# A change to a kernel

A Trainium2 kernel in raw Bass. Each change is traced through the code before it is run; then its result is given, and at the end why.

## The inputs

From the reference program:

~~~python
kernel_name = 'mk_prb_d1_jaxref_r4_a8c214'
_drawn_inputs = setup_inputs
def setup_inputs(seed: int=0):
    np.random.seed(seed)
    _w = jnp.asarray
    def _L0_attn_setup():
        import jax, jax.numpy as jnp
        import numpy as np
        LAMBDA_0 = 1.0
        EPS = 1e-06
        key = jax.random.key(seed)
        ks = jax.random.split(key, 5)
        B, T, D, H = (4, 512, 256, 128)
        x = jax.random.normal(ks[0], (B, T, D), dtype=jnp.float32)
        Wq = jax.random.normal(ks[1], (H, D), dtype=jnp.float32) * D ** (-0.5)
        Wk = jax.random.normal(ks[2], (H, D), dtype=jnp.float32) * D ** (-0.5)
        Wv = jax.random.normal(ks[3], (H, D), dtype=jnp.float32) * D ** (-0.5)
        Wo = jax.random.normal(ks[4], (D, H), dtype=jnp.float32) * H ** (-0.5)
        bq = jnp.zeros((H,), jnp.float32)
        bk = jnp.zeros((H,), jnp.float32)
        bv = jnp.zeros((H,), jnp.float32)
        bo = jnp.zeros((D,), jnp.float32)
        return {'x': x, 'Wq': Wq, 'bq': bq, 'Wk': Wk, 'bk': bk, 'Wv': Wv, 'bv': bv, 'Wo': Wo, 'bo': bo}
    _L0_attn_in = _L0_attn_setup()
    def _L0_ffn_setup():
        import jax, jax.numpy as jnp
        import numpy as np
        IN_DIM = 256
        OUT_DIM = 256
        NUM_EXPERTS = 8
        TOP_K = 2
        key = jax.random.key(seed)
        ks = jax.random.split(key, 5)
        s = 1.0 / np.sqrt(IN_DIM)
        x = jax.random.normal(ks[0], (4, 512, IN_DIM), dtype=jnp.float32)
        Wg = jax.random.uniform(ks[1], (IN_DIM, NUM_EXPERTS), jnp.float32, -s, s)
        bg = jnp.zeros((NUM_EXPERTS,), jnp.float32)
        We = jax.random.uniform(ks[2], (NUM_EXPERTS, OUT_DIM, IN_DIM), jnp.float32, -s, s)
        be = jax.random.uniform(ks[3], (NUM_EXPERTS, OUT_DIM), jnp.float32, -s, s)
        return {'x': x, 'Wg': Wg, 'bg': bg, 'We': We, 'be': be}
    _L0_ffn_in = _L0_ffn_setup()
    _d = {'L0_attn_x': _L0_attn_in['x'], 'L0_attn_Wq': _L0_attn_in['Wq'], 'L0_attn_bq': _L0_attn_in['bq'], 'L0_attn_Wk': _L0_attn_in['Wk'], 'L0_attn_bk': _L0_attn_in['bk'], 'L0_attn_Wv': _L0_attn_in['Wv'], 'L0_attn_bv': _L0_attn_in['bv'], 'L0_attn_Wo': _L0_attn_in['Wo'], 'L0_attn_bo': _L0_attn_in['bo'], 'L0_ffn_Wg': _L0_ffn_in['Wg'], 'L0_ffn_bg': _L0_ffn_in['bg'], 'L0_ffn_We': _L0_ffn_in['We'], 'L0_ffn_be': _L0_ffn_in['be']}
    _x0 = _d['L0_attn_x']
    _d['L0_attn_x'] = jax.random.normal(jax.random.fold_in(jax.random.key(seed), 1), (4, 2048, 256), dtype=_x0.dtype)
    del _x0
    return _d
def setup_inputs(seed=0):
    import zlib
    import numpy as np
    out = dict(_drawn_inputs(seed))
    spreads = {'L0_attn_bq': (0.0, 0.1),
     'L0_attn_bk': (0.0, 0.1),
     'L0_attn_bv': (0.0, 0.1),
     'L0_attn_bo': (0.0, 2.0),
     'L0_ffn_bg': (0.0, 2.0)}
    factors = {'L0_ffn_Wg': 8.0, 'L0_ffn_We': 8.0, 'L0_ffn_be': 191.986}
    for name, (base, spread) in spreads.items():
        noise = np.random.default_rng([zlib.crc32(name.encode()), seed]).standard_normal(out[name].shape)
        drawn = base * np.exp(spread * noise) if base else spread * noise
        out[name] = jnp.asarray(drawn.astype(out[name].dtype))
    for name, factor in factors.items():
        out[name] = (out[name] * factor).astype(out[name].dtype)
    return out
~~~

## The kernel

This version passes the check below. Parts that the changes do not touch are left out, as marked.

~~~python
from contextlib import ExitStack
import concourse.bass as bass
from concourse import mybir
F32 = mybir.dt.float32
F32R = mybir.dt.float32r
I32 = mybir.dt.int32
BF16 = mybir.dt.bfloat16
F16 = mybir.dt.float16
ALU = mybir.AluOpType
ACT = mybir.ActivationFunctionType
AX = mybir.AxisListType.X
P = 128
LN_EPS = 1e-5
NORM_EPS = 1e-6
BLK = 32
# ... lines 16 to 44 left out
        for engine, time in takers(job):
# ... lines 46 to 50 left out
    def __init__(self):
        self.n, self.at = 0, {}
    def add(self, key):
        self.n += 1
        self.at[key] = self.n
class Steps:
    def __init__(self, eng, sem):
        self.eng, self.sem, self.base, self.n = eng, sem, 0, 0
    def done(self, ins):
        ins.then_inc(self.sem, 1)
        self.n += 1
    def wait(self, but=0):
        self.eng.wait_ge(self.sem, self.base + (self.n - but))
    def loop(self, i, per):
        self.start = self.base + self.n
        self.base, self.n = self.start + i * per, 0
    def end(self, rounds, per):
        assert self.n == per, (self.n, per)
        self.base, self.n = self.start + rounds * per, 0
def build(nc, x, wqkvg, bias_row, we, be_bo, wo, out):
    B, T, D = x.shape
    H = wo.shape[0]
    E = be_bo.shape[0] - 1
    DC = D // P
    K = T // P
    NP = B * K
    N = B * T
    NQ = 3 * H + E
    HALF = P // 2
    NJ = HALF // BLK
    RANKS = 2
    QK = 4
    NQR = K // QK
    QT_TILES = QK * B
    CAP = N + P
# ... lines 86 to 96 stand in the diff
    ys_v = [t[0:N, :].rearrange("(b k p) d -> k p b d", p=P, b=B) for t in ys]
    rows = [nc.dram_tensor(f"rows{r}", [E * CAP + SPARE * P, ROW], F32, kind="Internal").ap() for r in range(RANKS)]
    v_dram = nc.dram_tensor("v_dram", [K, P, B, H], F32, kind="Internal").ap()
    CLASSES = (1, 6, K - 1)
    grades = [newton_scales(1.0 + P * k) for k in CLASSES]
    start64, scales64 = newton_scales(1.0 + HALF)
    NIT64 = len(scales64) - 1
    GROWS = B * 3 * (E + 1)
    X16 = 64.0
    NS = 8
    HALVES = 2
    def chunk_of(s, n):
        return (s + 1, s + NS)[n] if s < NS - 1 else (0, K - 1)[n]
    def pair_of(s):
        return 2 * s, 2 * s + 1
    slot_of = {chunk_of(s, n): (s, n) for s in range(NS) for n in range(2)}
    def first_of(s):
        return 0 if chunk_of(s, 0) else 1
    def grade_of(k):
        return next(c for c, most in enumerate(CLASSES) if k <= most)
    def scales_of(s, n):
        if n == HALVES:
            return scales64
        return grades[grade_of(chunk_of(s, n))][1] if chunk_of(s, n) else [1.0]
    def nit_of(s, n):
        return len(scales_of(s, n)) - 1
    def low_of(s, n):
        return nit_of(s, n) - (1 if n == HALVES else 2)
    def plan_of(s):
        plan = []
        for n in range(3):
            for it in range(nit_of(s, n)):
                kind = "low" if it < low_of(s, n) - 1 else "both" if it == low_of(s, n) - 1 else "whole"
                plan += [(n, "T", it, kind), (n, "X", it, "last" if it == nit_of(s, n) - 1 else kind)]
            if n == HALVES:
                plan += [(n, "F", 0, "")] + [(n, "V", part, "") for part in range(4)]
# ... lines 133 to 165 left out
    for i, (s, n, step, it) in enumerate(turns):
# ... lines 167 to 175 left out
        elif last:
            dve_at.add((s, n, "D", 0))
# ... lines 178 to 194 left out
            dve_at.add((s, n, "H", it))
        for q in range(NS):
            if packed[q] == i:
                act_at.add((q, HALVES, "R", 0))
                dve_at.add((q, HALVES, "I", 0))
                pool_at.add((q, HALVES, "S", 0))
                pool_at.add((q, HALVES, "L", 0))
    assert B == 4 and D == 2 * H and H == P and K == 2 * NS
    assert NJ == RANKS and NQR == 4 and N // P + E == 2 * PAIRS and 2 * SPARE == QT_TILES
    with ExitStack() as ctx:
        def sem(name):
            return ctx.enter_context(nc.semaphore(name))
        def sb_in(stack):
            return lambda name, shape, dt=F32: stack.enter_context(nc.sbuf_tensor(name, shape, dt))
        def ps_in(stack):
            return lambda name, shape: stack.enter_context(nc.psum_tensor(name, shape, F32))
        sb = sb_in(ctx)
        GR = sb("GR", [P, NP, 2 * P])
        QT = sb("QT", [P, NP, P])
        sdot = sb("sdot", [P, NP])
        RDall = sb("RDall", [P, NP])
        ident = sb("ident", [P, P])
        gates = sb("gates", [P, NP, E + 1])
        with ExitStack() as s0:
            ring0 = sb_in(s0)("ring0", [P, QT_TILES, D + 4])
        wo_hi = sb("wo_hi", [P, D], F32R)
        wo_lo = sb("wo_lo", [P, D], F32R)
        bebo4 = sb("bebo4", [GROWS, B, D], F32R)
        g_parts = sb("g_parts", [P, NP, 3, E + 1])
        wo_land = sb("wo_land", [P, D])
        be_land = sb("be_land", [GROWS, D])
        be_lo = sb("be_lo", [GROWS, D])
        be_hi = sb("be_hi", [GROWS, D], F32R)
        mask_hi = sb("mask_hi", [P, B])
        mask_lo = sb("mask_lo", [P, B])
# ... lines 230 to 235 stand in the diff
            chosen_w = sb("chosen_w", [P, NP // 2, E])
            place = sb("place", [P, NQR, RANKS, QT_TILES], I32)
            tail_place = sb("tail_place", [P, RANKS, E], I32)
            total = sb("total", [P, RANKS, E])
            token = sb("token", [P, NP], I32)
            spare_id = sb("spare_id", [P, QT_TILES], I32)
            lane = sb("lane", [P, 1])
            upto = sb("upto", [P, E, E])
            tiles_a = sb("tiles_a", [P, RANKS, E])
            tiles_b = sb("tiles_b", [P, RANKS, E])
            cum = sb("cum", [P, RANKS, E])
            cum_in = sb("cum_in", [P, RANKS, E, E])
            past = sb("past", [P, RANKS, E])
            skip = sb("skip", [P, RANKS, E])
            found = sb("found", [P, 2 * RANKS])
            table = sb("table", [P, 2 * RANKS], I32)
            twoI = sb("twoI", [P, P])
            firstI = [sb(f"firstI{c}", [P, P]) for c in range(len(CLASSES))]
            firstI64 = sb("firstI64", [P, P])
            deltaI = sb("deltaI", [P, P])
            ident16 = sb("ident16", [P, P], F16)
            before_me = sb("before_me", [P, P], BF16)
            ones = sb("ones", [P, P], BF16)
            with ExitStack() as s1:
                sb = sb_in(s1)
                ps = ps_in(s1)
                ring = [ring0, sb("ring1", [P, QT_TILES, D + 4]), ring2]
                qx = [sb(f"qx{i}", [P, B, DC, P]) for i in range(2)]
                wq = sb("wq", [P, DC, NQ])
                bias_bc = sb("bias_bc", [P, NQ])
                mean = sb("mean", [P, NP])
                rstd = sb("rstd", [P, NP])
                shift = sb("shift", [P, NP])
                qkv0 = sb("qkv0", [P, B, NQ])
                ksq = sb("ksq", [P, B, H], BF16)
# ... lines 271 to 296 left out
                region_lane = sb("region_lane", [P, E])
                taken = sb("taken", [P, RANKS, E])
                taken_new = sb("taken_new", [P, RANKS, E])
                taken16 = sb("taken16", [P, RANKS, E], BF16)
                tx = [ps(f"tx{i}", [P, B, P]) for i in range(2)]
                tu = [ps(f"tu{i}", [P, B, P]) for i in range(2)]
                qb = [ps(f"qb{i}", [P, 512]) for i in range(2)]
                psS = ps("psS", [P, B, P])
                psC = ps("psC", [P, RANKS, QT_TILES, E])
            with ExitStack() as s2f:
                sb = sb_in(s2f)
                X = [sb(f"X{i}", [P, B, P]) for i in range(NS)]
                sb("gap_f", [P, 64 + 2 * NS * P])
                Vn = [sb(f"Vn{i}", [P, B, P]) for i in range(NS)]
            with ExitStack() as s2:
                sb = sb_in(s2)
                ps = ps_in(s2)
                Xr = [sb(f"Xr{i}", [P, 2, B, P], F16)[:, 0] for i in range(NS)]
                sb("gap", [P, 64])
                Sr = [sb(f"Sr{i}", [P, B, P], F16) for i in range(NS)]
                Vr = [sb(f"Vr{i}", [P, 2, B, P], F16)[:, 0] for i in range(NS)]
                Sl = [sb(f"Sl{i}", [P, B, P], F16) for i in range(NS)]
                Fst = [t[0:HALF].rearrange("r b (h c) -> r (b h) c", h=2).rearrange("r (h b) c -> r h b c", h=2)
                       for t in Vn]
                bank = [ps(f"bank{i}", [P, B, P]) for i in range(8)]
                pA = [bank[i] for i in (0, 1, 4, 5, 6, 2, 3, 7)]
                pA2 = [t[:].rearrange("p b n -> p (b n)") for t in pA]
            ring2_flat = ring2[:].rearrange("p a n -> p (a n)")
            Sst = [ring2_flat[:, s * B * P:(s + 1) * B * P].rearrange("p (b n) -> p b n", b=B) for s in range(NS)]
            with ExitStack() as s3b:
                sb = sb_in(s3b)
                work = sb("work", [P, BLK, BLK])
                prod = sb("prod", [P, BLK, BLK])
                below = sb("below", [P, BLK, BLK])
                RD = sb("RD", [P, BLK])
# ... lines 332 to 338 stand in the diff
                pP = ps("pP", [P, B, 2 * P])
                pU = ps("pU", [P, B, 2 * P])
                pYb = ps("pYb", [P, BLK // 2, P])
                pWork = pP[:].rearrange("p b n -> p (b n)").rearrange("p (c r) -> p c r", c=BLK)
                pXs = [pYb[:, 4 * i:4 * i + 4, :].rearrange("p (t c) m -> p t c m", c=DC) for i in range(2)]
                pYs = [pYb[:, 8 + 4 * i:12 + 4 * i, :].rearrange("p (t c) m -> p t (c m)", c=DC) for i in range(2)]
            with ExitStack() as s3c:
                pYa = ps_in(s3c)("pYa", [P, BLK // 2, P])
        with ExitStack() as s4:
            sb = sb_in(s4)
            ps = ps_in(s4)
            Wst = [sb(f"Wst{i}", [P, B, P]) for i in range(2)]
            WT = sb("WT", [P, B, P])
            gst = sb("gst", [P, P])
            gT = sb("gT", [P, P], F32R)
            Vs = sb("Vs", [P, B, H])
            SD = sb("SD", [P, NP])
            upper = sb("upper", [P, P])
            PTm = sb("PTm", [P, B, P])
            MT = sb("MT", [P, B, H])
            O_hi = sb("O_hi", [P, B, P], F32R)
            O_lo = sb("O_lo", [P, B, P], F32R)
            xin = [sb(f"xin{i}", [P, B, D]) for i in range(2)]
            yin = [[sb(f"yin{r}_{i}", [P, B, D]) for i in range(2)] for r in range(RANKS)]
            obuf = [sb(f"obuf{i}", [P, B, D]) for i in range(2)]
            pWT = ps("pWT", [P, B, P])
            pPT = ps("pPT", [P, B, P])
            pOT = ps("pOT", [P, B, P])
            pM = ps("pM", [P, B, H])
            pOut = ps("pOut", [P, B, D])
            pG = ps("pG", [P, 512])
            pW = ps("pW", [P, B, P])
        weights_loaded = sem("weights_loaded")
        we_loaded = sem("we_loaded")
        consts_ready = sem("consts_ready")
        pool_step = sem("pool_step")
        dve_step = sem("dve_step")
        x_loaded = [sem(f"x_loaded{i}") for i in range(5)]
        var_ready = sem("var_ready")
        std_ready = sem("std_ready")
        rstd_ready = sem("rstd_ready")
        xn_ready = sem("xn_ready")
        xT_full = sem("xT_full")
        xT_kept = sem("xT_kept")
        uq_full = sem("uq_full")
        uq_kept = sem("uq_kept")
        qb_full = [sem(f"qb_full{i}") for i in range(2)]
        qkv_ready = sem("qkv_ready")
        squares_done = sem("squares_done")
        norm_ready = sem("norm_ready")
        u_ready = sem("u_ready")
        v_stored = [sem(f"v_stored{i}") for i in range(2)]
        gram_done = sem("gram_done")
        prefix_kept = sem("prefix_kept")
        second_ready = sem("second_ready")
        exp_ready = sem("exp_ready")
        chosen_ready = sem("chosen_ready")
        weight_ready = sem("weight_ready")
        taken_ready = sem("taken_ready")
        count_full = sem("count_full")
        place_ready = sem("place_ready")
        tail_ready = sem("tail_ready")
        labelled = sem("labelled")
# ... lines 402 to 411 left out
        xs_loaded = [sem(f"xs_loaded{i}") for i in range(SLOTS)]
        ys_sent = [sem(f"ys_sent{i}") for i in range(SLOTS)]
# ... lines 414 to 422 left out
        y_full = sem("y_full")
# ... lines 424 to 443 left out
        pt_full = sem("pt_full")
        pt_masked = sem("pt_masked")
        ot_full = sem("ot_full")
        ot_high = sem("ot_high")
        ot_ready = sem("ot_ready")
        m_full = sem("m_full")
        m_zeroed = sem("m_zeroed")
        m_kept = sem("m_kept")
        out_full = sem("out_full")
        in_loaded = [sem(f"in_loaded{i}") for i in range(2)]
        v_loaded = sem("v_loaded")
        in_summed = sem("in_summed")
        out_kept = sem("out_kept")
        out_ready = sem("out_ready")
        out_stored = [sem(f"out_stored{i}") for i in range(2)]
        block = ctx.enter_context(nc.Block())
        def within(g, n):
            return not isinstance(g, int) or g < n
        def grp(k):
            return bass.ds(k * B, B)
        CONSTS1 = 14
        CONSTS = 17
        def quarter(q):
            return slice(q * QT_TILES, (q + 1) * QT_TILES)
        def ring_of(k):
            return ring[k // QK % 3][:, k % QK * B:(k % QK + 1) * B, 2:2 + D]
        def columns(r):
            return slice(2 * r, 2 * r + ROW)
        def x_of(r):
            return slice(2, 2 + D) if r == 0 else slice(0, D)
        def id_of(r):
            return slice(0, 1) if r == 0 else slice(D + 1, D + 2)
        def gate_of(r):
            return slice(1, 2) if r == 0 else slice(D, D + 1)
        SENT = 16 * RANKS * B
# ... lines 479 to 484 stand in the diff
        spare_base = N
        @block.sync
        def _(sp):
            def load_x(k):
                if k >= 12:
                    sp.wait_ge(rows_out[k - 12], SENT)
                sp.dma_start(ring_of(k), x_v[k]).then_inc(x_loaded[load_group(k)[0]], 16)
            def store_v(k):
                sp.wait_ge(qkv_ready, (k + 1) * B)
                sp.dma_start(v_dram[k], qkv[k % 2][:, :, 2 * H:3 * H]).then_inc(v_stored[k % 2], 16)
            load_x(0)
            sp.dma_start(wq[:], wqkvg.rearrange("(c p) n -> p c n", p=P)).then_inc(weights_loaded, 16)
            sp.dma_start(bias_bc[:], bias_row.partition_broadcast(P)).then_inc(weights_loaded, 16)
            for k in range(1, 12):
                load_x(k)
            sp.dma_start(we_sb[:], we.rearrange("(c p) n -> p c n", p=P)).then_inc(we_loaded, 16)
            for k in range(K):
                store_v(k)
                if k + 6 >= 12 and k + 6 < K:
                    load_x(k + 6)
            sp.wait_ge(spare_ready, 1)
            for r in range(RANKS):
                sp.dma_start(rows[r][E * CAP:E * CAP + SPARE * P, :].rearrange("(u p) n -> p u n", p=P),
                             spare[:, SPARE:2 * SPARE, columns(r)]).then_inc(spare_out, 16)
            for k in range(2 * QK):
                sp.wait_ge(rows_out[k], 2 * SENT)
            sp.dma_start(wo_land[:], wo).then_inc(out_weights_loaded, 16)
            for n in range(B * 3):
                sp.dma_start(be_land[(E + 1) * n:(E + 1) * (n + 1), :], be_bo).then_inc(out_weights_loaded, 16)
            sp.wait_ge(tail_out, 16 * RANKS * E)
            sp.wait_ge(spare_out, 16 * RANKS)
            sp.wait_ge(table_ready, 1)
            sp.wait_ge(by_dve, dve_at.n)
            sp.wait_ge(by_act, act_at.n)
            for n in range(RANKS * PAIRS):
                r, slot = n // PAIRS, n % SLOTS
                if n >= SLOTS:
                    sp.wait_ge(ys_sent[slot], n // SLOTS * 32)
                for t in range(2):
# ... lines 524 to 530 stand in the diff
                    sp.wait_ge(blocks_gathered, 2 * NJ)
                if 0 <= k < K:
                    sp.dma_start(GR[:, grp(k), 0:P], v_dram[k]).then_inc(v_loaded, 16)
            def load_x_again(k, par):
                sp.dma_start(xin[par][:], x_v[k]).then_inc(in_loaded[par], 16)
            def load_ys(k, par):
                for r in range(RANKS):
                    sp.dma_start(yin[r][par][:], ys_v[r][k]).then_inc(in_loaded[par], 16)
            def store_out(k, par):
                sp.wait_ge(out_ready, k + 1)
                sp.dma_start(out_v[k], obuf[par][:]).then_inc(out_stored[par], 16)
# ... lines 542 to 548 stand in the diff
            for k in range(K):
                par = k % 2
                store_out(k, par)
                if k + 2 < K:
                    load_ys(k + 2, par)
                    load_x_again(k + 2, par)
            for par in range(2):
                sp.wait_ge(out_stored[par], 16 * (K // 2))
        @block.gpsimd
        def _(pool):
            gp = nc.gpsimd
            st = Steps(pool, pool_step)
            st.done(gp.memset(ident[:], 0.0))
            st.wait()
            gp.affine_select(out=ident[:], in_=ident[:], compare_op=ALU.not_equal, fill=1.0, base=0,
                            pattern=[[-1, P]], channel_multiplier=1).then_inc(consts_ready, 1)
            st.done(gp.iota(region_int[:], pattern=[[CAP, E]], base=0, channel_multiplier=0))
            st.done(gp.iota(lane_int[:], pattern=[[0, 1]], base=0, channel_multiplier=1))
            for e in range(E):
                gp.memset(rev[:, e:e + 1], float(E - e))
            gp.memset(taken[:], 0.0)
            gp.memset(taken16[:], 0.0).then_inc(consts_ready, 1)
            st.done(gp.memset(ones[:], 1.0))
            st.done(gp.memset(before_me[:], 1.0))
            st.done(gp.memset(upto[:], 1.0))
            st.wait()
            gp.affine_select(out=before_me[:], in_=before_me[:], compare_op=ALU.is_gt, fill=0.0, base=0,
                            pattern=[[1, P]], channel_multiplier=-1).then_inc(consts_ready, 1)
            gp.affine_select(out=upto[:], in_=upto[:], compare_op=ALU.is_ge, fill=0.0, base=0,
                            pattern=[[1, E], [-1, E]], channel_multiplier=0).then_inc(consts_ready, 1)
            st.done(gp.tensor_copy(region[:], region_int[:]))
            st.done(gp.tensor_copy(lane[:], lane_int[:]))
            st.wait()
            gp.tensor_tensor(region_lane[:], region[:], lane[:].broadcast_to([P, E]), ALU.add).then_inc(consts_ready, 1)
            pool.wait_ge(consts_ready, 5)
            gp.tensor_copy(GR[:, 0:B, 0:P], ident[:].unsqueeze(1).broadcast_to([P, B, P])).then_inc(consts_ready, 1)
# ... lines 585 to 597 left out
            def label(q):
# ... lines 599 to 602 left out
                gp.tensor_copy(rows_q[:, :, 0:D + 4:D + 3].bitcast(I32),
                              token[:, quarter(q)].unsqueeze(2).broadcast_to([P, QT_TILES, 2])).then_inc(labelled, 1)
                pool.wait_ge(weight_ready, q + 1)
                gp.tensor_copy(rows_q[:, :, 1:D + 3:D + 1], weight[:, quarter(q), :]).then_inc(labelled, 1)
# ... lines 607 to 647 left out
            def send_tails():
# ... lines 649 to 652 left out
                gp.tensor_copy(spare[:, :, 0:D + 4:D + 3].bitcast(I32),
# ... lines 654 to 712 left out
                    for k in range(2 * QK):
                        pool.wait_ge(rows_out[k], 2 * SENT)
                    pool.wait_ge(tail_out, 16 * RANKS * E)
                    pool.wait_ge(spare_out, 16 * RANKS)
                    gp.memset(ring2_flat[:, 0:NS * B * P], 0.0).then_inc(sst_clear, 1)
            pool.wait_ge(by_dve, dve_at.n)
            pool.wait_ge(by_act, act_at.n)
            for k in range(2 * QK):
                pool.wait_ge(rows_out[k], 2 * SENT)
            st.done(gp.memset(mask_hi[:], 1.0))
            st.done(gp.memset(mask_lo[:], 1.0))
            st.wait()
            for mask, lo, hi in ((mask_hi, 0, 2), (mask_lo, 2, 3)):
                step = 3 * (E + 1)
                st.done(gp.affine_select(out=mask[:], in_=mask[:], compare_op=ALU.is_ge, fill=0.0,
                                                base=-lo * (E + 1), pattern=[[-step, B]], channel_multiplier=1))
                st.wait()
                gp.affine_select(out=mask[:], in_=mask[:], compare_op=ALU.is_ge, fill=0.0,
                                        base=hi * (E + 1) - 1, pattern=[[step, B]], channel_multiplier=-1)\
                    .then_inc(consts_ready, 1)
            st.done(gp.memset(below[:], 1.0))
            st.wait()
            gp.affine_select(out=below[:], in_=below[:], compare_op=ALU.is_gt, fill=0.0, base=0,
                            pattern=[[1, BLK], [-1, BLK]], channel_multiplier=0).then_inc(consts3, 1)
            def send_back(n):
                r, slot = n // PAIRS, n % SLOTS
                for t in range(2):
                    pool.wait_ge(ys_ready, 2 * n + t + 1)
                    gp.indirect_dma_start(
                        ys[r], bass.IndirectOffsetOnAxis(ap=xs[slot][:, t, id_of(r)].bitcast(I32), axis=0),
                        xs[slot][:, t, x_of(r)], None).then_inc(ys_sent[slot], 16)
            for j in range(NJ):
                if j:
                    pool.wait_ge(panel_full, j * K)
                for par in range(2):
# ... lines 748 to 754 stand in the diff
            st.done(gp.memset(gst[:], 0.0))
            st.wait()
            gp.affine_select(out=upper[:], in_=upper[:], compare_op=ALU.is_ge, fill=0.0, base=0,
                                    pattern=[[1, P]], channel_multiplier=-1).then_inc(consts_ready, 1)
            def stage_gates(k):
                if not (isinstance(k, int) and k == 0):
                    pool.wait_ge(gt_full, k)
                gp.tensor_copy(gst[:, 0:GROWS].rearrange("p (b f) -> p b f", b=B),
                                      g_parts[:, grp(k)].rearrange("p b a e -> p b (a e)")).then_inc(gates_staged, 1)
            def add_in(k, par, i):
                pool.wait_ge(in_loaded[par], i * 48 + 48)
                gp.tensor_tensor(xin[par][:], xin[par][:], yin[0][par][:], ALU.add).then_inc(in_summed, 1)
            pool.wait_ge(gates_split, 1)
            stage_gates(0)
            pool.wait_ge(gates_staged, 1)
            for k in range(K - 2):
                par = k % 2
                stage_gates(k + 1)
                add_in(k, par, k // 2)
                pool.wait_ge(gates_staged, k + 2)
                pool.wait_ge(in_summed, k + 1)
            stage_gates(K - 1)
            for k in (K - 2, K - 1):
                add_in(k, k % 2, K // 2 - 1)
        @block.scalar
        def _(act):
            def copy(o, i, scale=1.0):
                return nc.scalar.activation(o, i, ACT.Copy, scale=scale)
            def sqrt_var(g):
                act.wait_ge(var_ready, g + 1)
                nc.scalar.activation(std[g % 2][:], veps[g % 2][:], ACT.Sqrt).then_inc(std_ready, 1)
            def normalise(g):
                act.wait_ge(rstd_ready, g + 1)
                xt = ring_of(g)
                for t in range(B):
# ... lines 790 to 851 left out
            for i, (s, n, step, it) in enumerate(turns):
# ... lines 853 to 855 left out
                if step == "T" and it == low - 1 and n == 0:
                    act.wait_ge(product, product_at.at[s, n, step, it])
                    copy(Sr[s][:], GR[:, grp(chunk_of(s, 1)), 0:P]).then_inc(by_act, 1)
                if step == "X" and it < nit - 1:
                    x = Xr if it < low - 1 else X
                    scale = scales_of(s, n)[it + 1] * (0.5 / X16 if it == low - 1 else 1.0)
                    copy(x[s][:], pA[s][:], scale).then_inc(by_act, 1)
                    if it == nit - 2:
                        act.wait_ge(by_act, act_at.at[s, n, "E", it])
                        copy(Sl[s][:], X[s][:], X16).then_inc(by_act, 1)
                elif step == "X" and n == HALVES:
                    act.wait_ge(by_dve, dve_at.at[s, n, "D", 0])
                    copy(X[s][0:HALF, :, HALF:P], X[s][HALF:P, :, HALF:P]).then_inc(by_act, 1)
                elif step == "AU":
                    copy(Vn[s][:], pA[s][:]).then_inc(by_act, 1)
                elif step == "G":
                    copy(GR[:, grp(chunk_of(s, n)), 0:P], pA[s][:]).then_inc(by_act, 1)
                elif step == "TR":
                    copy(GR[:, grp(chunk_of(s, n)), P:2 * P], pA[s][:]).then_inc(by_act, 1)
                elif step == "F":
                    copy(Vn[s][0:HALF].rearrange("p b n -> p (b n)"), pA2[s][0:HALF]).then_inc(by_act, 1)
                for q in range(NS):
                    if packed[q] == i:
                        act.wait_ge(by_pool, pool_at.at[q, HALVES, "C", 0])
                        pack_blocks(q, Sr[q])
                if i == CHOOSE_OTHER:
                    second_weight(NQR - 1)
            def keep_xs(n):
                act.wait_ge(xsT_full, n + 1)
                if n >= 2:
                    act.wait_ge(ys_full, n - 1)
                copy(xsT[n % 2][:], pXs[n % 2]).then_inc(xsT_kept, 1)
            def weigh(n):
                r, slot = n // PAIRS, n % SLOTS
                act.wait_ge(ys_full, n + 1)
# ... lines 891 to 899 stand in the diff
                    break
                act.wait_ge(yt_ready, 2 * j * K + 4)
                def keep_panel(g):
                    act.wait_ge(panel_full, g + (j * K + 1))
                    copy(GR[:, grp(g), BLK * (j + 1):2 * P], pP[:, :, BLK * (j + 1):2 * P]).then_inc(panel_kept, 1)
                def stage_yt(g, par):
                    for h in range(2):
                        copy(YT[par][y_rows(j, h), :, y_rows(j, h)], YTs[y_rows(j, h), grp(g), :]).then_inc(yt_ready, 1)
                with act.Fori(0, K // 2 - 1) as i:
                    for par in range(2):
                        keep_panel(i * 2 + par)
                        stage_yt(i * 2 + par + 2, par)
                keep_panel(K - 2)
                keep_panel(K - 1)
            act.wait_ge(yt_ready, 2 * (NJ - 1) * K + 4)
            def stage_yt4(k, par):
                for h in range(2):
                    rows64 = y_rows(NJ - 1, h)
                    copy(YT[par][rows64, :, rows64], YTs[rows64, grp(k), :]).then_inc(yt_ready, 1)
            def keep_w(k, par, done):
                act.wait_ge(w_full, k + 1)
                if done is not None:
                    act.wait_ge(m_full, done)
                copy(Wst[par][:], pW[:]).then_inc(w_staged, 1)
            def keep_wt(k):
                act.wait_ge(wt_full, k + 1)
                copy(WT[:], pWT[:]).then_inc(wt_ready, 1)
            def keep_ot(k):
                act.wait_ge(ot_full, k + 1)
                if not (isinstance(k, int) and k == 0):
                    act.wait_ge(out_full, k)
                copy(O_hi[:], pOT[:]).then_inc(ot_high, 1)
            def keep_m(k):
                act.wait_ge(m_full, k + 1)
                copy(MT[:], pM[:]).then_inc(m_kept, 1)
# ... lines 935 to 964 left out
        def _(dve):
# ... lines 966 to 976 left out
            def join_stats(g):
# ... lines 978 to 984 left out
                st.done(v.scalar_tensor_tensor(veps[g % 2][:], msum[:, :, 1], 1.0 / D, mdiff[:], ALU.mult, ALU.add))
# ... lines 986 to 1130 left out
            def make_table():
# ... lines 1132 to 1149 left out
                v.tensor_scalar(table[:, RANKS:2 * RANKS], found[:, RANKS:2 * RANKS], float(D), None, ALU.mult)
# ... lines 1151 to 1236 left out
            for j in range(NJ):
                dve.wait_ge(blocks_gathered, 2 * j + 1)
                v.tensor_copy(work[:, 0:BLK // 2], pWork[:, 0:BLK // 2])
                dve.wait_ge(blocks_gathered, 2 * j + 2)
                v.tensor_copy(work[:, BLK // 2:BLK], pWork[:, BLK // 2:BLK]).then_inc(blocks_copied, 1)
                dve.wait_ge(blocks_copied, j + 1)
                for c in range(BLK):
                    r = BLK - 1 - c
# ... lines 1245 to 1250 left out
                    st.done(v.tensor_tensor(prod[:, 0:r], work[:, c:c + 1, :].broadcast_to([P, r, BLK]),
                                            work[:, c + 1:BLK, c:c + 1].broadcast_to([P, r, BLK]), ALU.mult))
                    st.wait()
                    st.done(v.scalar_tensor_tensor(work[:, c + 1:BLK], prod[:, 0:r], RD[:, c:c + 1],
                                                   work[:, c + 1:BLK], ALU.mult, ALU.subtract, reverse1=True))
# ... lines 1256 to 1258 left out
                v.memset(work[:].rearrange("p a b -> p (a b)")[:, 0:BLK * BLK:BLK + 1], 1.0)\
                    .then_inc(blocks_factored, 1)
                for part, (c0, c1) in enumerate(Y_PARTS):
                    dve.wait_ge(y_full, len(Y_PARTS) * j + part + 1)
                    rd = int(part == 0)
                    for h in range(2):
                        if rd:
                            v.tensor_copy(RDall[y_rows(j, h)], pYa[0:BLK, 0, h * HALF:(h + 1) * HALF])
                        ins = v.tensor_copy(YTs[y_rows(j, h), :, c0:c1].rearrange("c p i -> c i p"),
                                            pYa[0:BLK, rd:rd + c1 - c0, h * HALF:(h + 1) * HALF])
                    ins.then_inc(y_kept, 1)
                dve.wait_ge(y_kept, len(Y_PARTS) * (j + 1))
# ... lines 1271 to 1275 left out
                if j == 0:
# ... lines 1277 to 1279 left out
                    def make_lt(g, par):
# ... lines 1281 to 1283 left out
                        for h in range(2):
                            rows, cols = y_rows(j, h), y_rows(j + 1, h)
                            v.tensor_tensor(LT[par][rows, :, cols], GR[rows, grp(g), cols],
                                            RDall[rows, grp(g)].unsqueeze(2).broadcast_to([BLK, B, BLK]),
                                            ALU.mult).then_inc(lt_ready, 1)
                    def update(g):
                        dve.wait_ge(update_full, g + (j * K + 1))
                        v.tensor_tensor(GR[:, grp(g), BLK:2 * P], GR[:, grp(g), BLK:2 * P],
                                        pU[:, :, BLK:2 * P], ALU.subtract).then_inc(update_done, 1)
# ... lines 1293 to 1301 left out
            dve.wait_ge(ys_ready, 2 * RANKS * PAIRS)
# ... lines 1303 to 1318 left out
            def finish(k, par, i):
# ... lines 1320 to 1325 left out
                v.tensor_tensor(obuf[par][:], obuf[par][:], xin[par][:], ALU.add).then_inc(out_ready, 1)
# ... lines 1327 to 1348 left out
        def _(pe):
# ... lines 1350 to 1440 left out
            for i, (s, n, step, it) in enumerate(turns):
# ... lines 1442 to 1469 left out
                elif step == "AU":
                    pe.wait_ge(uq_kept, 2 * K)
                    if nit:
                        pe.wait_ge(by_dve, dve_at.at[s, n, "D", 0])
# ... lines 1474 to 1511 left out
            def xs_transpose(n):
                r, slot = n // PAIRS, n % SLOTS
                pe.wait_ge(xs_loaded[slot], 32 * (n // SLOTS + 1))
                if n >= 2:
                    pe.wait_ge(xsT_kept, n - 1)
                at = x_of(r).start
                for t in range(2):
                    for c in range(DC):
                        ins = tr(pXs[n % 2][:, t, c], xs[slot][:, t, at + c * P:at + (c + 1) * P], ident[:])
                ins.then_inc(xsT_full, 1)
            def experts(n):
                r = n // PAIRS
                pe.wait_ge(xsT_kept, n + 1)
                if n >= 2:
                    pe.wait_ge(ys_ready, 2 * (n - 1))
                for t in range(2):
                    j = 2 * (n % PAIRS) + t
                    at = pe.value_load(table[j:j + 1, RANKS + r:RANKS + r + 1], min_val=0, max_val=(E - 1) * D)
                    for c in range(DC):
                        ins = mm(pYs[n % 2][:, t], xsT[n % 2][:, t, c], we_sb[:, c, bass.ds(at, D)],
                                 start=(c == 0), stop=(c == DC - 1))
                ins.then_inc(ys_full, 1)
            def y_transpose(j, part):
                if part == 0:
                    pe.wait_ge(blocks_factored, j + 1)
                    tr(pYa[0:BLK, 0], RD[:], ident[:])
                elif part:
                    pe.wait_ge(y_kept, len(Y_PARTS) * j + part)
                c0, c1 = Y_PARTS[part]
                for c in range(c0, c1):
                    ins = tr(pYa[0:BLK, c - c0 + (part == 0)], work[:, c], ident[:])
                ins.then_inc(y_full, 1)
            pe.wait_ge(by_dve, dve_at.n)
            pe.wait_ge(by_act, act_at.n)
            for j in range(NJ):
                if j:
                    pe.wait_ge(update_done, j * K)
                    pe.wait_ge(panel_kept, j * K)
                for c in range(BLK):
                    for h in range(2):
                        at = HALF * h + BLK * j
                        ins = mm(pWork[HALF * h:HALF * (h + 1), c], GR[:, :, at + c], ident[:, at:at + BLK],
# ... lines 1554 to 1569 stand in the diff
                    break
                c0 = BLK * (j + 1)
                def panel(g, par, seen):
                    pe.wait_ge(yt_ready, g * 2 + (2 * j * K + 2))
                    if seen:
                        pe.wait_ge(panel_kept, g + j * K)
                    for b in range(B):
                        ins = mm(pP[:, b, c0:2 * P], YT[par][:, b], prob(g, b, slice(0, P), slice(c0, 2 * P)),
                                 start=True, stop=True)
                    ins.then_inc(panel_full, 1)
                def trail(g, par, seen):
                    pe.wait_ge(lt_ready, g * 2 + (2 * j * K + 2))
                    if seen:
                        pe.wait_ge(update_done, g + j * K)
                    for b in range(B):
                        ins = mm(pU[:, b, c0:2 * P], LT[par][:, b], prob(g, b, slice(0, P), slice(c0, 2 * P)),
                                 start=True, stop=True)
                    ins.then_inc(update_full, 1)
                panel(0, 0, False)
                panel(1, 1, True)
                trail(0, 0, False)
                panel(2, 0, True)
                trail(1, 1, True)
                with pe.Fori(1, K // 2 - 1) as i:
                    for par in range(2):
                        g = i * 2 + par
                        panel(g + 1, 1 - par, True)
                        trail(g, par, True)
                panel(K - 1, 1, True)
                trail(K - 2, 0, True)
                trail(K - 1, 1, True)
            def q_of(k, b):
                return QT[:, bass.ds(k * B + b, 1), :].squeeze(1)
            def w_transpose(k, par):
                pe.wait_ge(w_staged, k + 1)
                for b in range(B):
# ... lines 1606 to 1644 left out
            pe.wait_ge(ys_ready, 2 * RANKS * PAIRS)
            def last_panel(k, par, seen):
                pe.wait_ge(yt_ready, k * 2 + (2 * (NJ - 1) * K + 2))
# ... lines 1648 to 1676 left out
def kernel(**inputs):
# ... lines 1678 to 1681 left out
    E, O, D = a["L0_ffn_We"].shape
    arrays = {
# ... lines 1684 to 1686 left out
        "we": a["L0_ffn_We"].transpose(2, 0, 1).reshape(D, E * O),
# ... lines 1688 to 1701 left out
~~~

## The check

Each version is built for the chip and then run in the instruction-level simulator with its race detector on. The run must end, and the outputs must be finite and agree with the reference within bounds. A version can fail by a data race, a semaphore race, a deadlock, NaN or inf, wrong values, a read of memory that it has not written, or a refusal by the build. The simulator fills memory that was never written with NaN and refuses most reads of bytes that still belong to an earlier tile.

## Change 1, to the kernel above

~~~diff
--- before.py
+++ after.py
@@ -86,11 +86,13 @@
     SPARE = E
     PAIRS = (N // P + E) // 2
     ROW = D + 2
-    SLOTS = 8
+    SLOTS = 12
+    MAIN_SLOTS = 8
+    FIRST_PAIRS = 42
     BIG = 8388608.0
     Y_PARTS = ((0, 10), (10, 21), (21, 32))
-    Y_AFTER = 23
-    V_AFTER = SLOTS + 2
+    Y_AFTER = 26
+    V_AFTER = SLOTS
     x_v = x.rearrange("b (k p) d -> k p b d", p=P)
     out_v = out.rearrange("b (k p) d -> k p b d", p=P)
     ys = [nc.dram_tensor(f"ys{r}", [N + 2 * SPARE * P, D], F32, kind="Internal").ap() for r in range(RANKS)]
@@ -230,6 +232,8 @@
         with ExitStack() as sm:
             sb = sb_in(sm)
             we_sb = sb("we_sb", [P, DC, E * D])
+            with ExitStack() as sw:
+                xs_more = [sb_in(sw)(f"xs{i}", [P, 2, ROW]) for i in range(MAIN_SLOTS, SLOTS)]
             ring2 = sb("ring2", [P, QT_TILES, D + 4])
             chosen = sb("chosen", [P, RANKS, NP, E], BF16)
             weight = sb("weight", [P, NP, RANKS])
@@ -332,7 +336,7 @@
                 YTs = sb("YTs", [P, NP, BLK])
                 YT = [sb(f"YT{i}", [P, B, P]) for i in range(2)]
                 LT = [sb(f"LT{i}", [P, B, P]) for i in range(2)]
-                xs = [sb(f"xs{i}", [P, 2, ROW]) for i in range(SLOTS)]
+                xs = [sb(f"xs{i}", [P, 2, ROW]) for i in range(MAIN_SLOTS)] + xs_more
                 xsT = [sb(f"xsT{i}", [P, 2, DC, P]) for i in range(2)]
             with ExitStack() as s3:
                 ps = ps_in(s3)
@@ -479,6 +483,10 @@
         def load_group(k):
             return ((0, 1), (1, 1), (2, 2), (2, 2), (3, 4), (3, 4), (3, 4), (3, 4), (4, 4), (4, 4), (4, 4), (4, 4),
                     (0, 2), (1, 2), (2, 4), (2, 4))[k]
+        def pairs_of(j):
+            return range(FIRST_PAIRS) if j == 0 else range(FIRST_PAIRS, RANKS * PAIRS)
+        def uses(s):
+            return len(range(s, RANKS * PAIRS, SLOTS))
         def y_rows(j, h):
             return slice(HALF * h + BLK * j, HALF * h + BLK * (j + 1))
         spare = ring[2]
@@ -524,7 +532,7 @@
                     j = 2 * (n % PAIRS) + t
                     at = sp.value_load(table[j:j + 1, r:r + 1], min_val=0, max_val=E * CAP + (SPARE - 1) * P)
                     sp.dma_start(xs[slot][:, t], rows[r][bass.ds(at, P), :]).then_inc(xs_loaded[slot], 16)
-                k = n - PAIRS - V_AFTER
+                k = n - FIRST_PAIRS - V_AFTER
                 if k == 0:
                     sp.wait_ge(v_stored[0], 16 * K // 2)
                     sp.wait_ge(v_stored[1], 16 * K // 2)
@@ -542,7 +550,7 @@
             for k in range(2):
                 load_x_again(k, k)
             for s in range(SLOTS):
-                sp.wait_ge(ys_sent[s], RANKS * PAIRS // SLOTS * 32)
+                sp.wait_ge(ys_sent[s], uses(s) * 32)
             sp.wait_ge(y_full, len(Y_PARTS) * NJ)
             load_ys(0, 0)
             load_ys(1, 1)
@@ -748,7 +756,7 @@
                     gp.tensor_copy(YT[par][:], ident[:].unsqueeze(1).broadcast_to([P, B, P])).then_inc(yt_blank, 1)
                     if j == 0:
                         gp.memset(LT[par][:], 0.0).then_inc(lt_blank, 1)
-                for n in range(j * PAIRS, (j + 1) * PAIRS):
+                for n in pairs_of(j):
                     send_back(n)
             pool.wait_ge(ys_full, RANKS * PAIRS)
             st.done(gp.memset(upper[:], 1.0))
@@ -891,9 +899,10 @@
                 for t in range(2):
                     copy(xs[slot][:, t, x_of(r)], pYs[n % 2][:, t], xs[slot][:, t, gate_of(r)]).then_inc(ys_ready, 1)
             for j in range(NJ):
-                keep_xs(j * PAIRS)
-                for n in range(j * PAIRS, (j + 1) * PAIRS):
-                    if n + 1 < (j + 1) * PAIRS:
+                pairs = pairs_of(j)
+                keep_xs(pairs[0])
+                for n in pairs:
+                    if n + 1 in pairs:
                         keep_xs(n + 1)
                     weigh(n)
                 if j == NJ - 1:
@@ -1554,16 +1563,19 @@
                                  start=True, stop=True)
                     if c % (BLK // 2) == BLK // 2 - 1:
                         ins.then_inc(blocks_gathered, 1)
+                    if c == BLK // 2 - 1:
+                        for n in pairs_of(j)[0:2]:
+                            xs_transpose(n)
                 pe.wait_ge(blocks_copied, j + 1)
                 if j == 0:
                     pe.wait_ge(we_loaded, 16)
                     pe.wait_ge(table_ready, 1)
-                xs_transpose(j * PAIRS)
-                for n in range(j * PAIRS, (j + 1) * PAIRS):
-                    if n + 1 < (j + 1) * PAIRS:
+                pairs = pairs_of(j)
+                for n in pairs:
+                    if n + 1 in pairs[2:]:
                         xs_transpose(n + 1)
                     experts(n)
-                    part = n - j * PAIRS - Y_AFTER
+                    part = n - pairs[0] - Y_AFTER
                     if 0 <= part < len(Y_PARTS):
                         y_transpose(j, part)
                 if j == NJ - 1:
~~~

### Trace

**1. Hunks in order.**
- Constants: `SLOTS` 8→12, new `MAIN_SLOTS = 8` and `FIRST_PAIRS = 42`, `Y_AFTER` 23→26, `V_AFTER` 10→12.
- SBUF: `xs8`..`xs11` are allocated in stack `sw` after `we_sb`, and `sw` closes before `ring2` is allocated.
- `xs` becomes eight buffers of stack `s3b` plus `xs_more`.
- Helpers `pairs_of` and `uses` are added.
- Sync: the `v_dram` loads start at `n - FIRST_PAIRS - V_AFTER`, and the closing `ys_sent` wait uses `uses(s) * 32`.
- GpSimd and ScalarE: the pair loops run over `pairs_of(j)`.
- TensorE: two `xs_transpose` calls move between the two halves of the gather, and the pair loop is split 42/30.

**2. Pair counts.** With B=4, T=2048, D=256 and E=8: N=8192, K=16, PAIRS=(64+8)/2=36, so there are 72 pairs. `pairs_of(0)` is 0..41 and `pairs_of(1)` is 42..71. Slot use is 72/12, so `uses(s)` is 6 for every slot and the closing wait is 192. `send_back` adds 2×16 per pair, so six uses give 192. The totals agree.

**3. Y parts.** For j=0 the parts run at n=26, 27, 28, and for j=1 at 68, 69, 70. All are below 72, so `y_full` still reaches 3·NJ.

**4. V loads.** `k = n - 54` gives k=0 at n=54 and k=15 at n=69, so all 16 are issued. At k=0 the queue waits for `blocks_gathered` 4. Could that deadlock with the moved transposes? The j=1 gather holds `xs_transpose(42)` and `(43)` between its halves. These need slots 6 and 7 loaded four times (`32 * (n // SLOTS + 1)` = 128), and those loads were issued at n=42 and 43, before n=54. They also need `xsT_kept` 41 and 42, which come from ScalarE's `keep_xs(40)` and `keep_xs(41)` in the first batch. Nothing there waits on the V load.

**5. Moved transposes and PSUM.** `pXs` lies in `pYb`, which follows `pP` and `pU` (two banks each), so it occupies banks 4 and 5, while the gather writes `pWork` in `pP`, banks 0 and 1. Are the old contents of banks 4 and 5 finished at j=0? TensorE has already waited `by_dve` and `by_act` at their full totals before the gather. The data come through `xs_loaded`, whose loads the sync queue issues only after `table_ready`. For j=1, `xsT_kept` guards the reuse of `pXs`. In the loop, `n + 1 in pairs[2:]` skips exactly the two already done, so pair 44 is transposed at n=43. That order closes.

**6. ScalarE order.** `keep_xs(pairs[0])`, then `keep_xs(n+1)` and `weigh(n)` alternate. `keep_xs(n)` waits `ys_full` n-1, which is `experts(n-2)`, earlier on TensorE. No cycle appears.

**7. xs_more against ring2.** `sw` closes, so `xs8`..`xs11` and `ring2` start at the same byte. Is `ring2` dead when `xs8` is first loaded at n=8? Before the loop the sync queue waits `rows_out[k]` at `2 * SENT`, then `tail_out`, `spare_out`, `by_dve` and `by_act`. The first three cover the row scatters and the spare rows; the last two cover the solver steps that follow the use of `Sst`. The internals of those steps are left out, but the printed waits are the full totals. No failure is visible on this side.

**8. xs_more against stack s4.** `sm` and `s4` are sibling blocks, both opened at the same level after `mask_lo`, so both start at the same base. Does an s4 buffer now fall on a live `xs`? Offsets per partition from that base:
- `sm`: `we_sb` is 2·2048·4 = 16384 B, so it ends at 16384. Each `xs` is 2·258·4 = 2064 B: `xs8` 16384–18448, `xs9` to 20512, `xs10` to 22576, `xs11` to 24640.
- `s4`: `Wst` 2×2048 → 4096; `WT` → 6144; `gst` → 6656; `gT` → 7168; `Vs` → 9216; `SD` → 9472; `upper` → 9984; `PTm` → 12032; `MT` → 14080; `O_hi` → 16128; `O_lo` → 18176; `xin0` 18176–22272; `xin1` 22272–26368.

So `xin0` covers the tail of `xs8`, all of `xs9` and most of `xs10`, and `xin1` covers the rest of `xs10` and all of `xs11`. Small alignment padding would not separate ranges this large. Before the change these bytes belonged to `ring2`, long dead by then.

**9. When xin is written.** After the pair loop, the sync queue runs `for k in range(2): load_x_again(k, k)`, and only then `for s in range(SLOTS): sp.wait_ge(ys_sent[s], uses(s) * 32)`. `load_x_again` has no wait of its own. What has the queue waited for by then? At n=68..71, `sp.wait_ge(ys_sent[slot], n // SLOTS * 32)` asks 160 of slots 8..11, meaning pairs 56..59 have been sent. The queue then issues the loads of pairs 68..71 into `xs8`..`xs11`. The n=69 trip also issues V load 15, whose wait on `blocks_gathered` was taken at n=54. None of this says that pairs 68..71 have landed or been consumed.

**10. Consequence.** `load_x_again(0, 0)` writes `xin0` while the loads of pairs 68, 69 and 70 may still be writing the same bytes. TensorE's `xs_transpose`, ScalarE's `weigh` and GpSimd's `send_back` of those pairs also still have to touch them. Could queue order save the two loads? The Trainium skill's page on DMA says that DMAs on the same queue are not ordered in completion and that only the full completion semaphore orders them. Even a landed load would leave the later readers unordered with the `xin` write. The wait that would order them, `ys_sent[s]` at 192, stands after it on the same queue.

**11. Other s4 writers.** `load_ys` comes after the `ys_sent` waits. `upper` and `gst` on GpSimd lie below 16384, over `we_sb`, and follow `ys_full` at 72. `O_lo` overlaps the start of `xs8`, but is produced much later. Only `xin` is exposed.

**12. Weighing.** The counts, the split and the moved transposes hold. The overlap of `xin0` and `xin1` with `xs8`..`xs11` is unordered on every schedule, since no wait stands between. Corrupted row ids or values could follow, but the race detector should meet the unordered DMA write first. The forecast is a data race in SBUF.

Verdict before the run: it fails with a data race (chance of passing: 4 in 100).

### Result

The version failed with a data race.

~~~text
RaceCondition: Single-core race (core 0)
WRITE(xin0) without proper synchronization with prior op WRITE(xs9) that updates xs_loaded9 to 176, but this WRITE only waited on xs_loaded9 >= 160. Both are SDMA packets (numbered per (queue, engine) ring, over the whole run, in the order their producers registered them): prior is packets on HWDGE queue of SP (qSPDynamicHW) engines 0,1,2,3,4,5,6,7,8,9,10,11,12,13,14,15 (#203 on engine 0); current is packets on HWDGE queue of SP (qSPDynamicHW) engines 0,1,2,3,4,5,6,7,8,9,10,11,12,13,14,15 (#210 on engine 0): same ring (engine 0), but no packet from #203 up to (not including) #210 carries DMB o [cut]
Prior Instruction I-2157 :  SP DMACopy out=[dt.float32@xs9_set:[[516, 128], [1, 258]], R64[SP_bcreg0_lo:SP_bcreg0_hi]] in=[dt.float32@rows1_set:R[SP_tmp_2155][[258, 128], [1, 258]], R64[SP_bcreg0_lo:SP_bcreg0_hi]] queue=qSPDynamicHW mode=Copy oob_is_err=True cce_op=AluOpType.bypass single_packet=False ant_dge_precooked=True  update:S[xs_loaded9]+=16
Current Instruction I-2231 :  SP DMACopy out=[dt.float32@xin0_set:[[1024, 128], [256, 4], [1, 256]]] in=[dt.float32@in_x_set:[[256, 128], [524288, 4], [1, 256]]] queue=qSPDynamicHW mode=Copy oob_is_err=True cce_op=AluOpType.bypass single_packet=False ant_dge_precooked=True  update:S[in_loaded0]+=16
~~~

## Trying a fix

Steps 8 to 10 found it: `load_x_again(0, 0)` writes `xin0` with `xs_loaded9` guaranteed only to 160, while pair 69 raises it to 176. The `ys_sent` totals must come first. Step 11's `O_lo` overlaps `xs8` equally unguarded, so ScalarE needs them before `O_hi`, which `O_lo` likely follows.

~~~diff
--- before.py
+++ after.py
@@ -548,8 +548,8 @@
                 sp.wait_ge(out_ready, k + 1)
                 sp.dma_start(out_v[k], obuf[par][:]).then_inc(out_stored[par], 16)
+            for s in range(SLOTS):
+                sp.wait_ge(ys_sent[s], uses(s) * 32)
             for k in range(2):
                 load_x_again(k, k)
-            for s in range(SLOTS):
-                sp.wait_ge(ys_sent[s], uses(s) * 32)
             sp.wait_ge(y_full, len(Y_PARTS) * NJ)
             load_ys(0, 0)
@@ -922,4 +922,6 @@
                 keep_panel(K - 1)
             act.wait_ge(yt_ready, 2 * (NJ - 1) * K + 4)
+            for s in range(SLOTS):
+                act.wait_ge(ys_sent[s], uses(s) * 32)
             def stage_yt4(k, par):
                 for h in range(2):
~~~

`ys_sent` at 192 follows the load, transpose, weighing and send of every pair in its slot, so `xin` and `O_lo` then find the bytes free. The sends need nothing that ScalarE does after its last `weigh`, so no cycle arises, and the `in_loaded` total of 48 stays. The remaining risk is an overlap among left-out lines, such as a late user of `ring2` or a writer of `O_lo` that does not follow `ot_high`. Chance of passing: 85 in 100.

The patched version passed the check.

The pass bears out the moved `ys_sent` loop as a cure for the `xin` race; the patched version was not run on a chip. Pair 69 raises `xs_loaded9` twice: its first load to 176, which the message names, and its second to 192. "Equally unguarded" is too strong for `O_lo`: ScalarE issues its `O_hi` copies after its last `weigh`, and the vector queue waits for `ys_ready` at 144, so for a writer of `O_lo` behind either of these only the send of pair 68 is left open. It gives up starting the first two `xin` loads before the last sends. The ScalarE waits rest on a guess at left-out lines, were not run alone, and ask for all twelve slots where `O_lo` meets only `xs8`, so they may add more order than needed.

## Why change 1 failed

Sharing a queue does not order a later DMA's write after an earlier DMA's write; the Trainium skill's DMA page gives the full completion semaphore as the order a kernel can rely on. A buffer laid over an `xs` slot may be written only after that slot's last send has completed. A chip could lose expert rows or their ids. Before the change `xin` lay over dead `ring2`, whose last uses the sync queue had waited for ahead of the pair loop, so `load_x_again` needed no wait.

The trace in hindsight. Steps 8 to 10 decided it: the byte table, the 160 asked of slots 8 to 11, and the late `ys_sent` loop all hold. Step 11's "Only `xin` is exposed" rests on left-out lines: `O_lo` (16128 to 18176) covers 1792 bytes of `xs8`, and no printed line of the failing version orders its write after the `send_back` of pair 68. That is likely a second hazard; no run showed it, and the patched version guards it with ScalarE's waits if `O_lo` is written after `O_hi`. Step 7 also leans on left-out solver lines. The patched version keeps the counts, the 42/30 split and the moved transposes, so those doubts are settled in the simulator.

To carry over. When buffers move into a stack whose bytes a later sibling stack reuses, add up both layouts and, for each overlapping later write, find a completion wait on the last use of the old buffer that is ordered before that write.
